# A change to a kernel

A Trainium2 kernel in raw Bass. Each change is traced through the code before it is run; then its result is given, and at the end why.

## The inputs

From the reference program:

~~~python
kernel_name = 'mk_macaron_d1_jaxref_r8_90f061'
~~~

The reference program's inputs, by name, type and shape:

~~~text
L0_attn_x: float32 [8, 1024, 128]
L0_attn_W_in: float32 [128, 772]
L0_attn_conv_w: float32 [512, 4]
L0_attn_conv_b: float32 [512]
L0_attn_dt_bias: float32 [4]
L0_attn_A_log: float32 [4]
L0_attn_D: float32 [4]
L0_attn_norm_w: float32 [256]
L0_attn_W_out: float32 [256, 128]
L0_ffn_router_w: float32 [8, 128]
L0_ffn_w_gate: float32 [8, 128, 256]
L0_ffn_w_up: float32 [8, 128, 256]
L0_ffn_w_down: float32 [8, 256, 128]
~~~

## The kernel

This version passes the check below. Parts that the changes do not touch are left out, as marked.

~~~python
import concourse.bass as bass
from concourse import mybir
from contextlib import ExitStack
P = 128
D = 128
BATCH, SEQ = 8, 1024
N = BATCH * SEQ
TILES = N // P
E = 8
H = 256
WROW = 4 * H + 4 * D
DOWN = 4 * H
LN_EPS = 1e-5
INNER = 2 * D
HEADS, HD = 4, 64
STATE = 128
# ... lines 17 to 20 left out
CT = SEQ // P
FLOOR = -110.0
SPARE = E // 2
# ... lines 24 to 34 left out
        self.index, self.first, self.tiles, self.pair, self.home = index, first, tiles, pair, home
# ... lines 36 to 39 left out
    out, first, pair = [], 0, 0
    for i, (n, home) in enumerate(zip(sizes, homes)):
        out.append(Group(i, first, n, pair, home))
        first, pair = out[-1].end, out[-1].pair_end
    return out
HOMES = (8, 16, 16, 24)
LAYER1 = groups_of((8, 16, 16, 24), (0, 1, 2, 3))
LAYER2 = groups_of((24, 16, 16, 8), (3, 1, 2, 0))
# ... lines 48 to 51 left out
    def __init__(self, eng, sem, base=0):
        self.eng, self.sem, self.base, self.n = eng, sem, base, 0
# ... lines 54 to 57 left out
def bc(ap, shape):
    return ap.broadcast_to(shape)
# ... lines 60 to 62 left out
def build(nc, io, out):
    ctx = ExitStack()
    with ctx:
        def sb(name, shape, dt=fp32):
            return ctx.enter_context(nc.sbuf_tensor(name, shape, dt))
        def sem(name):
            return ctx.enter_context(nc.semaphore(name))
# ... lines 70 to 75 left out
        x_sb = sb("x_sb", [P, TILES, D])
        xn_sb = sb("xn_sb", [P, TILES, D])
        ident = sb("ident", [P, P])
        before_bf = sb("before_bf", [P, P], bf16)
        ones_bf = sb("ones_bf", [P, P], bf16)
        upto = sb("upto", [P, P])
        after = sb("after", [P, P])
        ones = sb("ones", [P, P])
# ... lines 84 to 93 left out
        dt_bias = sb("dt_bias", [P, HEADS])
        neg_a = sb("neg_a", [P, HEADS])
        d_skip = sb("d_skip", [P, HEADS])
        SIDE = CH * SEQ + CT * ZW
        shared = sb("shared", [P, 2 * SIDE], f32r)
        w_res = shared[:, 0:E * WROW].rearrange("p (e f) -> p e f", e=E)
        w_dram = nc.dram_tensor("w_split", (E * P, WROW), fp32, kind="Internal").ap()
        xd_dram = [nc.dram_tensor(f"x_dispatched{h}", ((2 * (n + SPARE) - 1) * P, D), fp32, kind="Internal").ap()
                   for h, n in enumerate(HOMES)]
        yd_dram = [nc.dram_tensor(f"y_dispatched{h}", ((2 * (n + SPARE) - 1) * P, D), fp32, kind="Internal").ap()
                   for h, n in enumerate(HOMES)]
        def rsqrt(c, r, v, tmp):
            c(nc.vector.tensor_scalar(r.bitcast(i32), v.bitcast(i32), -0.5, float(0x5F3759DF), ALU.mult, ALU.add))
            for _ in range(3):
                c(nc.vector.tensor_tensor(tmp, r, r, ALU.mult))
                c(nc.vector.scalar_tensor_tensor(out=tmp, in0=tmp, scalar=-0.5, in1=v, op0=ALU.mult, op1=ALU.mult))
                c(nc.vector.scalar_tensor_tensor(out=r, in0=tmp, scalar=1.5, in1=r, op0=ALU.add, op1=ALU.mult))
# ... lines 111 to 116 stand in the diff
                self.st = sb("ln_stats", [P, CT, 6])
                self.mv = sb("ln_moments", [P, CT, 2])
                self.var = sb("ln_var", [P, CT])
# ... lines 120 to 125 stand in the diff
                for c in range(CT):
                    last = nc.vector.bn_aggr(self.mv[:, c, :], self.st[:, c, :])
# ... lines 128 to 143 stand in the diff
            def __init__(self, tb):
                self.w_in = tb("w_in", [D, ZW + CONV])
                self.cw = tb("conv_w_rows", [D, CONV_K, CONV])
                self.scaled = tb("w_scaled", [D, CONV])
                self.norm_w = tb("norm_w", [P, 2])
# ... lines 149 to 152 left out
            def load(self, sp):
                for to, of in ((self.w_in[:], io["W_in"]), (self.cw[:], io["conv_wT"].partition_broadcast(P)),
                               (conv_b[:], io["conv_bT"]), (w_out[:], io["W_out"].rearrange("(c p) d -> p c d", p=P)),
                               (self.norm_w[:], io["norm_wT"]), (dt_bias[:], io["dt_bias"].partition_broadcast(P)),
                               (neg_a[:], io["A_log"].partition_broadcast(P)), (d_skip[:], io["D"].partition_broadcast(P))):
# ... lines 158 to 176 left out
            def act_end(self, act):
                act.wait_ge(self.s_al, 1)
                nc.scalar.activation(neg_a[:], neg_a[:], ACT.Exp).then_inc(self.s_a, 1)
# ... lines 180 to 182 left out
        class Setup:
            def __init__(self):
                self.s_x = [sem(f"x_loaded{b}") for b in range(BATCH)]
# ... lines 186 to 202 left out
            def fill(self, sp, home):
                rows = 2 * (HOMES[home] + SPARE) * P
# ... lines 205 to 207 left out
                sp.dma_start(most, bc(zeros[:].unsqueeze(1), list(most.shape))).then_inc(self.s_fill[home], 16)
                sp.dma_start(rest, zeros[:, 0:3 * D]).then_inc(self.s_fill[home], 16)
            def high(self, act, e):
# ... lines 211 to 214 left out
                nc.scalar.activation(down[:, :, 0, :], down[:, :, 1, :].bitcast(fp32), ACT.Copy).then_inc(self.s_high, 1)
            def low(self, dve, e):
# ... lines 217 to 250 left out
        class Combine:
# ... lines 252 to 258 left out
            def wait_done(self, eng, tiles):
                eng.wait_ge(self.s_both, tiles + self.shift)
# ... lines 261 to 270 left out
            def dve(self, dve, t):
# ... lines 272 to 274 left out
                nc.vector.scalar_tensor_tensor(out=x_sb[:, t, :], in0=y[0][:], scalar=gate[:, 0, t:t + 1],
                                               in1=x_sb[:, t, :], op0=ALU.mult, op1=ALU.add).then_inc(self.s_one, 1)
                dve.wait_ge(self.s_one, n + 1)
                nc.vector.scalar_tensor_tensor(out=x_sb[:, t, :], in0=y[1][:], scalar=gate[:, 1, t:t + 1],
                                               in1=x_sb[:, t, :], op0=ALU.mult, op1=ALU.add).then_inc(self.s_both, 1)
        class Router:
            def __init__(self, tag, tb, groups):
# ... lines 282 to 307 left out
                self.s_xn = sem(f"{tag}_normed")
# ... lines 309 to 322 left out
            def stats(self, dve, c, tiles, first):
                for t in tiles:
                    last = nc.vector.bn_stats(self.st[:, t - first, :], x_sb[:, t, :])
                c(last)
            def moments(self, dve, c, first, n):
                for j in range(n):
                    last = nc.vector.bn_aggr(self.mv[:, j, :], self.st[:, j, :])
                c(last)
                self.factors(dve, c, first, n)
            def factors(self, dve, c, first, n):
                c(nc.vector.tensor_scalar(self.var[:, 0:n], self.mv[:, 0:n, 1], LN_EPS, None, ALU.add))
                need(dve, self.s_xn, first // 2)
                rsqrt(c, self.rstd[:, 0:n], self.var[:, 0:n], self.newton[:, 0:n])
                nc.vector.scalar_tensor_tensor(out=self.shift[:, 0:n], in0=self.mv[:, 0:n, 0], scalar=-1.0,
# ... lines 337 to 346 stand in the diff
                need(pe, self.s_xT, k - reused + 1)
                for j in range(2):
                    last = pe.transpose(ps[:, j * P:(j + 1) * P], xn_sb[:, 2 * k + j, :], ident[:])
                last.then_inc(self.s_tr, 1)
            def xT_copy(self, act, k, ps):
                need(act, self.s_lg, k - 3)
                act.wait_ge(self.s_tr, k + 1)
                nc.scalar.activation(self.xT[k % 4][:], ps, ACT.Copy).then_inc(self.s_xT, 1)
# ... lines 355 to 400 left out
            def bases(self, dve, c, g, ps, ps_total):
                n = g.tiles
                full = [P, n, E]
                at = self.at[:, 0:n, :]
# ... lines 405 to 417 left out
            def rows(self, dve, c, g):
                n = g.tiles
                tiles = slice(g.first, g.end)
                work, work2, at = self.work[:, 0:n, :], self.work2[:, 0:n], self.at[:, 0:n, :]
# ... lines 422 to 459 left out
        class Experts:
            def __init__(self, tag, tb, groups, router):
# ... lines 462 to 478 left out
                self.s_sg = sem(f"{tag}_silu")
# ... lines 480 to 485 left out
                self.s_y = sem(f"{tag}_out_rows")
# ... lines 487 to 490 left out
            def rows(self, dram, i):
                at = 2 * (i - self.group[i].pair) * P
                return dram[self.group[i].home][at:at + self.live(i) * P, :].rearrange("(j p) d -> p j d", p=P)
            def load(self, sp, i):
# ... lines 495 to 497 left out
                sp.dma_start(self.xr[i % XB][:, 0:self.live(i), :], self.rows(xd_dram, i)).then_inc(self.s_xr[i % XB], 16)
            def store(self, sp, i):
                sp.wait_ge(self.s_y, i + 1)
                need(sp, self.s_yo[i % 2], 16 * (i // 2))
                sp.dma_start(self.rows(yd_dram, i), self.yr[i % 2][:, 0:self.live(i), :]).then_inc(self.s_yo[i % 2], 16)
# ... lines 503 to 523 left out
            def gate_up(self, pe, i):
# ... lines 525 to 527 left out
                for u in range(self.live(i)):
                    w = self.weights(i, u)
                    to = b_gu[i % 2][:, u * 512:(u + 1) * 512]
                    high, low = self.xh[i % 3][:, u * P:(u + 1) * P], self.xl[i % 3][:, u * P:(u + 1) * P]
# ... lines 532 to 543 left out
            def down(self, pe, i):
                pe.wait_ge(self.s_hl, i + 1)
                need(pe, self.s_y, i)
                for u in range(self.live(i)):
                    w = self.weights(i, u)
                    to = b_dn[:, u * 2 * D:(u + 1) * 2 * D]
                    for c in range(2):
                        at = DOWN + c * 2 * D
# ... lines 552 to 554 left out
            def silu(self, act, i):
# ... lines 556 to 558 left out
                nc.scalar.activation(self.sg[i % 2][:, 0:n, :], b_gu[i % 2][:].rearrange("p (u f) -> p u f", u=2)[:, 0:n, 0:H],
                                     ACT.Silu).then_inc(self.s_sg, 1)
# ... lines 561 to 566 left out
            def x_high(self, act, i):
# ... lines 568 to 570 left out
                nc.scalar.activation(self.xh[i % 3][:, 0:n], b_x[:, 0:n], ACT.Copy).then_inc(self.s_xh, 1)
            def out_low(self, act, i):
# ... lines 573 to 575 left out
                nc.scalar.activation(self.yl[i % 2][:, 0:n, :], both[:, 0:n, 1, :], ACT.Copy).then_inc(self.s_ylow, 1)
            def hidden(self, dve, i):
                dve.wait_ge(self.s_sg, i + 1)
# ... lines 579 to 595 left out
            def out_rows(self, dve, i):
# ... lines 597 to 600 left out
                nc.vector.tensor_tensor(self.yr[i % 2][:, 0:n, :], both[:, 0:n, 0, :], self.yl[i % 2][:, 0:n, :], ALU.add
                                        ).then_inc(self.s_y, 1)
# ... lines 603 to 629 left out
        def mixer(tmp, r, s_w2, setup):
            def tb(name, shape, dt=fp32):
                return tmp.enter_context(nc.sbuf_tensor(name, shape, dt))
            combine = Combine(tb, 0, LAYER1)
            xTb = [tb("xT_high", [D, 4 + SEQ], f32r), tb("xT_low", [D, 4 + SEQ], f32r)]
            side = [shared[:, s * SIDE:(s + 1) * SIDE].bitcast(fp32) for s in range(2)]
            cT = [[side[s][:, k * SEQ:(k + 1) * SEQ] for k in range(CH)] for s in range(2)]
            zr = [side[s][:, CH * SEQ:].rearrange("p (c w) -> p c w", w=ZW) for s in range(2)]
            dt = [tb(f"dt{s}", [P, CT, HEADS]) for s in range(2)]
            da = [tb(f"da{s}", [P, CT, HEADS]) for s in range(2)]
# ... lines 640 to 647 stand in the diff
            mm = [tb(f"mix{i}", [P, HEADS, P]) for i in range(2)]
            xdt = [tb(f"x_dt{i}", [P, HEADS, HD]) for i in range(2)]
            xw = [tb(f"x_end{i}", [P, HEADS, HD]) for i in range(2)]
            xsd = [tb(f"x_skip{i}", [P, HEADS, HD]) for i in range(2)]
            state = tb("state", [STATE, HEADS, HD])
            y = [tb(f"y{i}", [P, HEADS, HD]) for i in range(2)]
            junk = tb("squares", [P, INNER])
            junk2 = tb("squares2", [P, D])
            yT = tb("yT", [P, INNER])
# ... lines 657 to 666 stand in the diff
            s_xl = sem("m_xT_low")
            s_cv = sem("m_conv")
            s_ce = sem("m_conv_copied")
            s_z = sem("m_z")
            s_zc = sem("m_z_copied")
# ... lines 672 to 675 left out
            s_da = sem("m_da")
            s_dm = sem("m_da_masked")
            s_xd = sem("m_x_skip")
            s_tk = sem("m_tokens_turned")
# ... lines 680 to 682 left out
            s_sg = sem("m_segments")
# ... lines 684 to 690 left out
            s_y = sem("m_y")
            s_yt = sem("m_y_turned")
            s_yc = sem("m_y_copied")
            s_o = sem("m_out")
            s_q1 = sem("m_ssq1")
# ... lines 696 to 708 stand in the diff
            SEND = [CT * g.end // CT + COUNTS + 1 for g in LAYER2[0:2]]
            FREE = TILES - 2 * CT + 5
            def turned_y(t):
                return b_up[:, INNER:] if t < FREE else b_acc[t % 2][:, 0:INNER]
            def since(t, b, stage):
                return t - (CT * (b + 1) + stage)
            def sends(t):
                for g in LAYER2[0:2]:
                    at = g.first + 2 * (t - SEND[g.index])
# ... lines 718 to 747 stand in the diff
                        for n in sends(t):
                            r.scatter(pool, GROUP_OF[n // CT], n)
                @block.sync
                def _(sp):
                    sp.wait_ge(setup.s_wst, 16 * E)
                    for half, done in ((0, TILES - CT), (1, TILES)):
                        sp.wait_ge(s_mid, done)
                        sp.wait_ge(s_y, done)
# ... lines 756 to 758 left out
                def _(pe):
                    def turn(b):
                        for h in range(2):
                            pe.wait_ge(norms.s_done, 2 * b + h + 1)
# ... lines 763 to 767 left out
                    def conv(b, g, first_tap=0, last_tap=CONV_K - 1):
# ... lines 769 to 775 left out
                        for tap in range(first_tap, last_tap + 1):
                            at = 1 + tap + 512 * h
# ... lines 778 to 782 left out
                    def zdt(b, c):
# ... lines 784 to 786 left out
                        at = 4 + P * c
                        for i, (x, w) in enumerate(((0, 0), (0, 1), (1, 0))):
                            last = pe.matmul(b_z[:, 0:ZW], xTb[x][:, at:at + P], wz[w][:], start=(i == 0), stop=(i == 2))
# ... lines 790 to 792 left out
                    def z_bank_free(pe):
                        if used[0]:
                            pe.wait_ge(s_zc, used[0])
                        if used[1]:
                            pe.wait_ge(s_q2, used[1])
# ... lines 798 to 801 left out
                    def front(t):
                        b, c = divmod(t, CT)
                        cols = slice(c * P, (c + 1) * P)
                        cs = cT[b % 2]
# ... lines 806 to 818 stand in the diff
                        pe.wait_ge(s_dm, t + 1)
                        pe.matmul(b_seg[:], after[:], dam[t % 2][:].rearrange("p h i -> p (h i)"), start=True,
                                  stop=True).then_inc(s_sg, 1)
                    def mid(t):
                        b, c = divmod(t, CT)
# ... lines 824 to 829 left out
                        if c:
                            pe.matmul(b_y[:, INNER:], cT[b % 2][3][:, c * P:(c + 1) * P],
                                      state[:].rearrange("p h d -> p (h d)"), start=True, stop=True)
                        pe.wait_ge(s_mm, t + 1)
                        for h in range(HEADS):
# ... lines 835 to 838 left out
                    def turn_y(t):
                        pe.wait_ge(s_y, t + 1)
                        if t < FREE:
                            pe.wait_ge(s_st, t + 1)
                        else:
                            pe.wait_ge(s_ce, 8 * B)
# ... lines 845 to 867 left out
                    for t in range(TILES):
                        b, c = divmod(t, CT)
                        more = b + 1 < B
# ... lines 871 to 912 left out
                def _(act):
                    def x_high(b):
                        for h in range(2):
# ... lines 916 to 919 left out
                            nc.scalar.activation(xTb[0][:, 4 + 512 * h:516 + 512 * h], b_acc[h][:], ACT.Copy).then_inc(s_xh, 1)
                    def conv_copy(b, g):
# ... lines 922 to 926 left out
                        nc.scalar.activation(cT[b % 2][k][:, 512 * h:512 * (h + 1)], b_acc[n % 2][:], ACT.Identity,
                                             bias=conv_b[:, k:k + 1]).then_inc(s_ce, 1)
                    def z_copy(b, c):
                        act.wait_ge(s_z, CT * b + c + 1)
                        nc.scalar.activation(zr[b % 2][:, c, :], b_z[:, 0:ZW], ACT.Copy).then_inc(s_zc, 1)
                    def silus(b):
# ... lines 933 to 935 left out
                        for k in (2, 3, 0, 1):
                            last = nc.scalar.activation(cT[b % 2][k][:], cT[b % 2][k][:], ACT.Silu)
                        last.then_inc(s_si, 1)
                        nc.scalar.activation(zr[b % 2][:, :, 0:INNER], zr[b % 2][:, :, 0:INNER], ACT.Silu).then_inc(s_sz, 1)
# ... lines 940 to 956 stand in the diff
                        act.wait_ge(s_yt, t + 1)
                        if t >= 1:
                            act.wait_ge(s_o, t)
                        nc.scalar.activation(yT[:], turned_y(t), ACT.Copy).then_inc(s_yc, 1)
# ... lines 961 to 964 left out
                        nc.scalar.activation(junk[:], y[t % 2][:].rearrange("p h d -> p (h d)"), ACT.Square,
                                             accum_out=ssq[t // CT % 2][:, t % CT:t % CT + 1]).then_inc(s_q1, 1)
                    def out_copy(t):
                        b, c = divmod(t, CT)
                        act.wait_ge(s_o, t + 1)
                        nc.scalar.activation(ob[b % 2][:, c, :], b_z[:, 0:D], ACT.Copy)
                        if t >= 1:
                            act.wait_ge(s_q2, t)
                        nc.scalar.activation(junk2[:], b_z[:, 0:D], ACT.Square,
                                             accum_out=ssq2[b % 2][:, c:c + 1]).then_inc(s_q2, 1)
                    x_high(0)
# ... lines 976 to 995 stand in the diff
                            y_copy(t - 1)
                        if more and c < ZSTEPS:
                            z_copy(b + 1, 2 * c)
                        for ahead, g in CONVS[c]:
                            if b + ahead < B:
# ... lines 1001 to 1003 left out
                        if more and c < ZSTEPS:
                            z_copy(b + 1, 2 * c + 1)
                        for q in range(ROUTED):
                            h = since(t, q, TURN)
                            if h in (0, 1):
                                act.wait_ge(r.s_tr, KS * q + 2 * h + 2)
# ... lines 1010 to 1022 stand in the diff
                    out_copy(TILES - 1)
                @block.vector
                def _(dve):
                    ch = Chain(dve, norms.s_chain, norms.chained)
                    rc = Chain(dve, r.s_ch)
                    def residual(t):
# ... lines 1029 to 1031 left out
                        norms.stats(ch, t)
                    def x_low(b):
                        for h in range(2):
                            dve.wait_ge(s_xh, 2 * b + h + 1)
                            cols = slice(4 + 512 * h, 516 + 512 * h)
                            nc.vector.tensor_tensor(xTb[1][:, cols], b_acc[h][:], xTb[0][:, cols].bitcast(fp32),
# ... lines 1038 to 1045 left out
                    def dt_end(b):
# ... lines 1047 to 1058 left out
                        nc.vector.tensor_scalar(da[b % 2][:], da[b % 2][:], FLOOR, None, ALU.max).then_inc(s_da, 1)
                        dve.wait_ge(s_da, b + 1)
                    def mix(t):
# ... lines 1062 to 1066 left out
                        nc.vector.tensor_tensor(gm[:], b_g[:, 0:P], upto[:], ALU.mult).then_inc(s_gm, 1)
# ... lines 1068 to 1070 left out
                        hd = [P, HEADS, HD]
                        nc.vector.tensor_tensor(xdt[i][:], tok[i][:, 0:INNER].rearrange("p (h d) -> p h d", d=HD),
                                                bc(dt[b % 2][:, c, :].unsqueeze(2), hd), ALU.mult).then_inc(s_x1, 1)
                        dve.wait_ge(s_eg, t + 1)
                        dve.wait_ge(s_gm, t + 1)
                        nc.vector.tensor_tensor(mm[i][:], seg[i][:], bc(gm[:].unsqueeze(1), [P, HEADS, P]), ALU.mult
                                                ).then_inc(s_mm, 1)
                        dve.wait_ge(s_x1, t + 1)
                        nc.vector.tensor_tensor(xw[i][:], xdt[i][:], bc(seg[i][:, :, P - 1:P], hd), ALU.mult).then_inc(s_xw, 1)
                    def after_mid(t):
                        b, c = divmod(t, CT)
                        i = t % 2
                        hd = [P, HEADS, HD]
# ... lines 1084 to 1090 stand in the diff
                        else:
                            nc.vector.tensor_copy(state[:], up).then_inc(s_st, 1)
                        if t >= 2:
                            dve.wait_ge(s_yt, t - 1)
# ... lines 1095 to 1101 stand in the diff
                            nc.vector.tensor_tensor(y[i][:], xsd[i][:], yd, ALU.add).then_inc(s_yd, 1)
                        dve.wait_ge(s_yd, t + 1)
                        dve.wait_ge(s_sz, b + 1)
# ... lines 1105 to 1126 stand in the diff
                    x_low(0)
                    for t in range(CT, 2 * CT):
                        residual(t)
                    norms.factors(dve, ch, 1)
                    x_low(1)
                    dt_raw(0)
                    dt_end(0)
                    for t in range(2 * CT, AHEAD):
                        residual(t)
                    mix(0)
                    for t in range(TILES):
                        b, c = divmod(t, CT)
                        if b + 1 < B and c == 4:
                            dt_raw(b + 1)
                        if t + 1 < TILES:
                            mix(t + 1)
                        if b + 2 < B and c == 5:
                            x_low(b + 2)
# ... lines 1145 to 1158 stand in the diff
                            for n in range(2):
# ... lines 1160 to 1167 stand in the diff
                                for k in range(2):
                                    r.choose(dve, rc, LAST_OF[q], k)
                                r.select(dve, rc, LAST_OF[q])
                            if since(t, q, COUNTS) == 0 and q in LAST_OF:
                                g = LAST_OF[q]
# ... lines 1173 to 1179 stand in the diff
        b_rx = b_r[:, 0:2 * P]
        def logits_at(g, k):
            at = R_LG + (2 * k - g.first) * E
            return b_r[:, at:at + 2 * E]
        def counts_at(g, bank=b_r):
            return bank[:, 0:g.tiles * E], bank[:, R_TOT:R_TOT + E]
        class Beside:
            def __init__(self, r, g, part, part_first, taken, start):
                self.r, self.g, self.part, self.part_first, self.taken, self.start = r, g, part, part_first, taken, start
                self.k0 = part_first // 2
                self.nk = g.end // 2 - self.k0
                self.chosen = start + self.nk
                self.placed = self.chosen + 2
                self.known = self.placed + 2
            def pe(self, pe, i):
                k = i - self.start
                if 0 <= k - 1 < self.nk:
                    self.r.logits(pe, self.k0 + k - 1, logits_at(self.g, self.k0 + k - 1), self.taken)
                if k == 0:
                    need(pe, self.r.s_lread, self.taken)
                    need(pe, self.r.s_cread, self.g.index)
                if 0 <= k < self.nk:
                    self.r.turn(pe, self.k0 + k, b_rx, 1)
                if i == self.placed:
                    self.r.counts(pe, self.g, *counts_at(self.g))
            def act(self, act, i):
                k = i - self.start
                if 0 <= k < self.nk:
                    self.r.xT_copy(act, self.k0 + k, b_rx)
                if 0 <= k + 1 < self.nk:
                    self.r.norm(act, self.k0 + k + 1, self.part, self.part_first)
            def dve(self, dve, c, i):
                if i == self.chosen:
                    n = self.g.end - self.part_first
                    at = (self.part_first - self.g.first) * E
                    self.r.take(dve, self.part_first, n, self.g.first, b_r[:, R_LG + at:R_LG + at + n * E], self.taken)
                    self.r.choose(dve, c, self.g, 0)
                if i == self.chosen + 1:
                    self.r.choose(dve, c, self.g, 1)
                    self.r.select(dve, c, self.g)
                if i == self.placed:
                    self.r.bases(dve, c, self.g, *counts_at(self.g))
                if i == self.placed + 1:
                    self.r.rows(dve, c, self.g)
                if i == self.known:
                    self.r.table(dve, c, self.g)
        def first_stage(tmp, mixer_weights, setup):
            def tb(name, shape, dt=fp32):
                return tmp.enter_context(nc.sbuf_tensor(f"f1_{name}", shape, dt))
# ... lines 1229 to 1231 left out
            beside = [Beside(r, LAYER1[2], 2, LAYER1[2].first, 2, 3), Beside(r, LAYER1[3], 3, LAYER1[3].first, 3, 18)]
# ... lines 1233 to 1246 left out
            with nc.Block() as block:
# ... lines 1248 to 1302 left out
                def _(act):
                    for g in LAYER1[0:2]:
                        for k in granules(g):
                            r.norm(act, k, g.index, g.first)
                        if g.index == 1:
                            for e in range(SOON_SPLIT):
                                setup.high(act, e)
                        for k in granules(g):
                            r.xT_copy(act, k, prologue_bank(k))
                    for e in range(SOON_SPLIT, E):
                        setup.high(act, e)
                    for i in range(-2, PAIRS + 2):
                        ex.act_step(act, i)
                        for s in beside:
                            s.act(act, i)
# ... lines 1318 to 1323 stand in the diff
                def _(dve):
                    c = Chain(dve, r.s_ch)
                    def loaded(g):
                        for b in range(g.first // CT, g.end // CT):
# ... lines 1328 to 1333 left out
                    def place(g):
                        r.bases(dve, c, g, *counts_at(g, first_banks[g.index]))
                        r.rows(dve, c, g)
# ... lines 1337 to 1352 left out
                    for i in range(-2, PAIRS + 2):
# ... lines 1354 to 1365 left out
                        if i == 14:
                            r.moments(dve, c, LAYER1[3].first, LAYER1[3].tiles)
# ... lines 1368 to 1376 left out
                    ln_chain = Chain(dve, norms.s_chain)
                    for t in range(CT):
                        norms.stats(ln_chain, t)
                    norms.factors(dve, ln_chain, 0)
                    norms.chained = ln_chain.n
                    mixer_weights.dve_end(dve)
        def last_stage(tmp, r, ex):
            combine = Combine(lambda name, shape, dt=fp32: tmp.enter_context(nc.sbuf_tensor(f"f2_{name}", shape, dt)), 1, LAYER2)
            s_out = sem("out_stored")
            last = LAYER2[3]
            beside = [Beside(r, LAYER2[2], BATCH - 2, CT * (BATCH - 2), BATCH - 2, 2),
                      Beside(r, last, BATCH - 1, last.first, BATCH - 1, 10)]
            SIGMOID = beside[1].known
            GATES = SIGMOID + 1
            LAG = 8
            SETTLED = 5
            def combined(i):
                at, done = 0, []
                for n in range(i + 1):
                    done = []
                    if at < TILES and n >= LAYER2_END[at] + SETTLED:
                        done = [at]
                        at += 1
                return done, at
            LAYER2_END = [g.pair_end for g in LAYER2 for _ in range(g.tiles)]
            with nc.Block() as block:
                @block.sync
                def _(sp):
# ... lines 1405 to 1409 left out
                    for b in range(BATCH):
                        combine.wait_done(sp, CT * (b + 1))
                        sp.dma_start(out[b * SEQ:(b + 1) * SEQ, :].rearrange("(t p) d -> p t d", p=P),
                                     x_sb[:, CT * b:CT * b + CT, :]).then_inc(s_out, 16)
                    sp.wait_ge(s_out, 16 * BATCH)
# ... lines 1415 to 1462 left out
        with ExitStack() as tmp:
            r2 = Router("r2", lambda name, shape, dt=fp32: tmp.enter_context(nc.sbuf_tensor(f"r2_{name}", shape, dt)), LAYER2)
# ... lines 1465 to 1491 left out
~~~

## The check

Each version is built for the chip and then run in the instruction-level simulator with its race detector on. The run must end, and the outputs must be finite and agree with the reference within bounds. A version can fail by a data race, a semaphore race, a deadlock, NaN or inf, wrong values, a read of memory that it has not written, or a refusal by the build. The simulator fills memory that was never written with NaN and refuses most reads of bytes that still belong to an earlier tile.

## Change 1, to the kernel above

~~~diff
--- before.py
+++ after.py
@@ -111,6 +111,7 @@
         class Norms:
             s_factors = sem("ln_factors")
             s_done = sem("ln_done")
+            s_plus = sem("ln_residual")
             s_chain = sem("ln_chain")
             chained = 0
             def __init__(self):
@@ -120,6 +121,7 @@
                 self.tmp = sb("ln_newton", [P, CT])
                 self.rstd = sb("ln_rstd", [P, CT])
                 self.shift = sb("ln_shift", [P, CT])
+                self.more = sb("ln_rstd_and_one", [P, CT])
             def stats(self, chain, t):
                 chain(nc.vector.bn_stats(self.st[:, t % CT, :], x_sb[:, t, :]))
             def factors(self, dve, chain, b):
@@ -128,16 +130,26 @@
                 chain(last)
                 chain(nc.vector.tensor_scalar(self.var[:], self.mv[:, :, 1], LN_EPS, None, ALU.add))
                 if b:
-                    dve.wait_ge(self.s_done, 2 * b)
+                    dve.wait_ge(self.s_plus, 2 * b)
                 rsqrt(chain, self.rstd[:], self.var[:], self.tmp[:])
+                chain(nc.vector.tensor_scalar(self.more[:], self.rstd[:], 1.0, None, ALU.add))
                 nc.vector.scalar_tensor_tensor(out=self.shift[:], in0=self.mv[:, :, 0], scalar=-1.0, in1=self.rstd[:],
                                                op0=ALU.mult, op1=ALU.mult).then_inc(self.s_factors, 1)
-            def act(self, act, b, h):
-                act.wait_ge(self.s_factors, b + 1)
+            def act(self, act, b, h, rstd=None, shift=None):
+                rstd = self.rstd[:] if rstd is None else rstd
+                shift = self.shift[:] if shift is None else shift
                 for c in range(4 * h, 4 * h + 4):
                     last = nc.scalar.activation(xn_sb[:, CT * b + c, :], x_sb[:, CT * b + c, :], ACT.Identity,
-                                                bias=self.shift[:, c:c + 1], scale=self.rstd[:, c:c + 1])
+                                                bias=shift[:, c:c + 1], scale=rstd[:, c:c + 1])
                 last.then_inc(self.s_done, 1)
+            def plus(self, act, b, h, more=None, shift=None):
+                more = self.more[:] if more is None else more
+                shift = self.shift[:] if shift is None else shift
+                act.wait_ge(self.s_done, 2 * b + 2)
+                for c in range(4 * h, 4 * h + 4):
+                    last = nc.scalar.activation(x_sb[:, CT * b + c, :], x_sb[:, CT * b + c, :], ACT.Identity,
+                                                bias=shift[:, c:c + 1], scale=more[:, c:c + 1])
+                last.then_inc(self.s_plus, 1)
         norms = Norms()
         class MixerWeights:
             STEPS = CONV_K + 2
@@ -337,10 +349,12 @@
                                                in1=self.rstd[:, 0:n], op0=ALU.mult, op1=ALU.mult).then_inc(self.s_ms, 1)
             def norm(self, act, k, part, first):
                 act.wait_ge(self.s_ms, part + 1)
+                self.normed(act, k, first, self.rstd[:], self.shift[:])
+            def normed(self, act, k, first, rstd, shift):
                 for t in (2 * k, 2 * k + 1):
                     j = t - first
                     last = nc.scalar.activation(xn_sb[:, t, :], x_sb[:, t, :], ACT.Identity,
-                                                bias=self.shift[:, j:j + 1], scale=self.rstd[:, j:j + 1])
+                                                bias=shift[:, j:j + 1], scale=rstd[:, j:j + 1])
                 last.then_inc(self.s_xn, 1)
             def turn(self, pe, k, ps, reused):
                 pe.wait_ge(self.s_xn, k + 1)
@@ -640,8 +654,8 @@
             e1 = tb("softplus_e", [P, CT, HEADS])
             e2 = tb("softplus_s", [P, CT, HEADS])
             e3 = tb("softplus_q", [P, CT, HEADS])
-            tok = [tb(f"tok{i}", [P, INNER + STATE + 2 * HEADS]) for i in range(2)]
-            exs = [tb(f"chunk_decay{i}", [P, 2 * HEADS]) for i in range(3)]
+            tok = [tb(f"tok{i}", [P, INNER + STATE]) for i in range(2)]
+            exs = [tb(f"chunk_decay{i}", [P, 2, CT, HEADS]) for i in range(2)]
             dam = [tb(f"da_masked{i}", [P, HEADS, P]) for i in range(2)]
             seg = [tb(f"decay{i}", [P, HEADS, P]) for i in range(2)]
             gm = tb("g_masked", [P, P])
@@ -657,10 +671,13 @@
             ob = [tb(f"out_rows{s}", [P, CT, D]) for s in range(2)]
             ssq = [tb(f"ssq{s}", [P, CT]) for s in range(2)]
             ssq2 = [tb(f"ssq2{s}", [P, CT]) for s in range(2)]
-            tn = tb("newton", [P, CT])
-            var2 = tb("rms_var", [P, CT])
+            tn = tb("newton", [P, 3 * CT])
+            var3 = tb("factor_var", [P, 3 * CT])
+            rstd3 = tb("factor_rstd", [P, 3 * CT])
+            mv2 = tb("factor_moments", [P, 2 * CT, 2])
+            shift2 = tb("factor_shift", [P, 2 * CT])
+            rstd_one = tb("factor_rstd_and_one", [P, CT])
             stmp = tb("state_decayed", [STATE, HEADS, HD])
-            r2 = tb("r2", [P, CT])
             b_acc, b_z, b_seg, b_g, b_tok, b_y, b_up = banks[0:2], banks[2], banks[3], banks[4], banks[5], banks[6], banks[7]
             s_tr = sem("m_turned")
             s_xh = sem("m_xT_high")
@@ -696,13 +713,14 @@
             s_q2 = sem("m_ssq2")
             s_x2 = sem("m_new_x")
             s_zz = sem("m_pad")
+            s_fac = sem("m_factors")
             B = BATCH
             groups = [(k, h) for h in range(2) for k in range(CH)]
             CONVS = [[(1, 3)], [(1, 4)], [(1, 5)], [(1, 6)], [(1, 7)], [], [(2, 0), (2, 1)], [(2, 2)]]
             EARLY = (2, 0)
             ZSTEPS = CT // 2
             ROUTED = BATCH - 1
-            STATS, MOMENTS, NORM, TURN, LOGITS, CHOOSE, COUNTS = (6, 7), 8, 9, 10, 12, 14, 15
+            STATS, MOMENTS, NORM, TURN, LOGITS, CHOOSE, COUNTS = (6, 7), 9, 10, 11, 13, 14, 15
             LAST_OF = {g.end // CT - 1: g for g in LAYER2}
             GROUP_OF = [g for g in LAYER2 for _ in range(g.tiles // CT)]
             KS = CT // 2
@@ -718,30 +736,21 @@
                     if g.first <= at < g.end:
                         return range(at, at + 2)
                 return range(0)
-            AHEAD = 2 * CT + 4
+            AHEAD = 2 * CT + 6
             with nc.Block() as block:
                 @block.gpsimd
                 def _(pool):
                     nc.gpsimd.memset(xTb[0][:, 0:4].bitcast(fp32), 0.0).then_inc(s_zz, 1)
                     nc.gpsimd.memset(xTb[1][:, 0:4].bitcast(fp32), 0.0).then_inc(s_zz, 1)
-                    def mask(t):
-                        b, c = divmod(t, CT)
-                        pool.wait_ge(s_da, b + 1)
-                        if t >= 2:
-                            pool.wait_ge(s_sg, t - 1)
-                        nc.gpsimd.tensor_tensor(dam[t % 2][:], bc(da[b % 2][:, c, :].unsqueeze(2), [P, HEADS, P]),
-                                                bc(upto[:].unsqueeze(1), [P, HEADS, P]), ALU.mult).then_inc(s_dm, 1)
                     def skip(t):
                         pool.wait_ge(s_tc, t + 1)
                         if t >= 2:
                             pool.wait_ge(s_y, t - 1)
                         nc.gpsimd.tensor_tensor(xsd[t % 2][:], tok[t % 2][:, 0:INNER].rearrange("p (h d) -> p h d", d=HD),
                                                 bc(d_skip[:].unsqueeze(2), [P, HEADS, HD]), ALU.mult).then_inc(s_xd, 1)
-                    mask(0)
                     skip(0)
                     for t in range(TILES):
                         if t + 1 < TILES:
-                            mask(t + 1)
                             skip(t + 1)
                         if SOON <= t + AHEAD + 2 < TILES:
                             combine.pool(pool, t + AHEAD + 2)
@@ -806,13 +815,15 @@
                         pe.wait_ge(s_si, b + 1)
                         if t >= 1:
                             pe.wait_ge(s_eg, t)
+                        pe.wait_ge(s_da, b + 1)
                         for j, k in enumerate((0, 1, 2)):
-                            pe.transpose(b_tok[:, j * P:(j + 1) * P], cs[k][:, cols], ident[:])
-                        pe.wait_ge(s_da, b + 1)
-                        at = INNER + STATE
-                        pe.matmul(b_tok[:, at:at + HEADS], upto[:], da[b % 2][:, c, :], start=True, stop=True)
-                        pe.matmul(b_tok[:, at + HEADS:at + 2 * HEADS], ones[:], da[b % 2][:, c, :], start=True,
-                                  stop=True).then_inc(s_tk, 1)
+                            last = pe.transpose(b_tok[:, j * P:(j + 1) * P], cs[k][:, cols], ident[:])
+                        if c == 0:
+                            every = da[b % 2][:].rearrange("p c h -> p (c h)")
+                            at, n = INNER + STATE, CT * HEADS
+                            pe.matmul(b_tok[:, at:at + n], upto[:], every, start=True, stop=True)
+                            last = pe.matmul(b_tok[:, at + n:at + 2 * n], ones[:], every, start=True, stop=True)
+                        last.then_inc(s_tk, 1)
                         g_bank_free(pe)
                         pe.matmul(b_g[:, 0:P], cs[2][:, cols], cs[3][:, cols], start=True, stop=True).then_inc(s_g, 1)
                         g_read[0] = (s_gm, t + 1)
@@ -940,17 +951,28 @@
                     def dt_exp(b):
                         act.wait_ge(s_d0, b + 1)
                         nc.scalar.activation(e2[:], e1[:], ACT.Exp, scale=-1.0).then_inc(s_d1, 1)
+                    def mask(t):
+                        b, c = divmod(t, CT)
+                        act.wait_ge(s_da, b + 1)
+                        if t >= 2:
+                            act.wait_ge(s_sg, t - 1)
+                        for h in range(HEADS):
+                            last = nc.scalar.activation(dam[t % 2][:, h, :], upto[:], ACT.Copy, scale=da[b % 2][:, c, h:h + 1])
+                        last.then_inc(s_dm, 1)
                     def front(t):
                         i = t % 2
+                        b, c = divmod(t, CT)
                         act.wait_ge(s_tk, t + 1)
                         if t >= 2:
                             act.wait_ge(s_mid, t - 1)
                             act.wait_ge(s_xd, t - 1)
                         n = INNER + STATE
                         nc.scalar.activation(tok[i][:, 0:n], b_tok[:, 0:n], ACT.Copy).then_inc(s_tc, 1)
-                        if t >= 3:
-                            act.wait_ge(s_y, t - 2)
-                        nc.scalar.activation(exs[t % 3][:], b_tok[:, n:n + 2 * HEADS], ACT.Exp)
+                        if c == 0:
+                            if b >= 2:
+                                act.wait_ge(s_y, CT * (b - 1))
+                            nc.scalar.activation(exs[b % 2][:].rearrange("p k c h -> p (k c h)"),
+                                                 b_tok[:, n:n + 2 * CT * HEADS], ACT.Exp)
                         act.wait_ge(s_sg, t + 1)
                         nc.scalar.activation(seg[i][:].rearrange("p h i -> p (h i)"), b_seg[:], ACT.Exp).then_inc(s_eg, 1)
                     def y_copy(t):
@@ -976,20 +998,29 @@
                     for g in range(8):
                         conv_copy(0, g)
                         z_copy(0, g)
+                        if g in (2, 3):
+                            norms.plus(act, 0, g - 2)
                         if g in (4, 5):
+                            act.wait_ge(norms.s_factors, 2)
                             norms.act(act, 1, g - 4)
                     x_high(1)
                     dt_exp(0)
                     silus(0)
+                    mask(0)
+                    mask(1)
                     conv_copy(1, 0)
                     conv_copy(1, 1)
                     front(0)
+                    for h in range(2):
+                        norms.plus(act, 1, h)
                     conv_copy(1, 2)
                     for t in range(TILES):
                         b, c = divmod(t, CT)
                         more = b + 1 < B
                         if t + 1 < TILES:
                             front(t + 1)
+                        if t + 2 < TILES:
+                            mask(t + 2)
                         if b + 2 < B and c == 5:
                             x_high(b + 2)
                         if t >= 1:
@@ -1010,13 +1041,16 @@
                                 for n in range(2):
                                     r.xT_copy(act, KS * q + 2 * h + n, b_g[:, n * 2 * P:(n + 1) * 2 * P])
                             if since(t, q, NORM) == 0:
+                                act.wait_ge(s_fac, q + 3)
                                 for n in range(KS):
-                                    r.norm(act, KS * q + n, q, CT * q)
+                                    r.normed(act, KS * q + n, CT * q, rstd3[:, 2 * CT:], shift2[:, CT:])
                         if more and c == 4:
                             dt_exp(b + 1)
-                        if b + 2 < B and c == 4:
-                            norms.act(act, b + 2, 0)
-                            norms.act(act, b + 2, 1)
+                        if b + 2 < B and c in (3, 4):
+                            act.wait_ge(s_fac, b + 1)
+                            norms.act(act, b + 2, c - 3, rstd3[:, CT:2 * CT], shift2[:, 0:CT])
+                        if b + 2 < B and c in (6, 7):
+                            norms.plus(act, b + 2, c - 6, rstd_one[:], shift2[:, 0:CT])
                         if more and c == 5:
                             silus(b + 1)
                     y_copy(TILES - 1)
@@ -1084,7 +1118,7 @@
                         up = b_up[:, 0:INNER].rearrange("p (h d) -> p h d", d=HD)
                         yd, yo = (b_y[:, n * INNER:(n + 1) * INNER].rearrange("p (h d) -> p h d", d=HD) for n in range(2))
                         if c:
-                            ch(nc.vector.tensor_tensor(stmp[:], state[:], bc(exs[t % 3][:, HEADS:].unsqueeze(2), hd), ALU.mult))
+                            ch(nc.vector.tensor_tensor(stmp[:], state[:], bc(exs[b % 2][:, 1, c, :].unsqueeze(2), hd), ALU.mult))
                         dve.wait_ge(s_mid, t + 1)
                         if c:
                             nc.vector.tensor_tensor(state[:], stmp[:], up, ALU.add).then_inc(s_st, 1)
@@ -1095,7 +1129,7 @@
                             dve.wait_ge(s_q1, t - 1)
                         dve.wait_ge(s_xd, t + 1)
                         if c:
-                            ch(nc.vector.tensor_tensor(y[i][:], yo, bc(exs[t % 3][:, 0:HEADS].unsqueeze(2), hd), ALU.mult))
+                            ch(nc.vector.tensor_tensor(y[i][:], yo, bc(exs[b % 2][:, 0, c, :].unsqueeze(2), hd), ALU.mult))
                             ch(nc.vector.tensor_tensor(y[i][:], y[i][:], xsd[i][:], ALU.add))
                             nc.vector.tensor_tensor(y[i][:], y[i][:], yd, ALU.add).then_inc(s_yd, 1)
                         else:
@@ -1105,22 +1139,40 @@
                         nc.vector.tensor_tensor(y[i][:], y[i][:], zr[b % 2][:, c, 0:INNER].rearrange("p (h d) -> p h d", d=HD),
                                                 ALU.mult).then_inc(s_y, 1)
                         dve.wait_ge(s_st, t + 1)
-                    def finish_scale(b):
-                        s = b % 2
-                        dve.wait_ge(s_q2, CT * b + CT)
-                        ch(nc.vector.tensor_scalar(var2[:], ssq[s][:], 1.0 / INNER, LN_EPS, ALU.mult, ALU.add))
-                        ch(nc.vector.tensor_scalar(tn[:], ssq2[s][:], 1.0 / D, None, ALU.mult))
-                        ch(nc.vector.scalar_tensor_tensor(out=var2[:], in0=var2[:], scalar=LN_EPS, in1=tn[:],
-                                                          op0=ALU.mult, op1=ALU.add))
-                        rsqrt(ch, r2[:], var2[:], tn[:])
-                    def add_normed(b):
-                        dve.wait_ge(norms.s_done, 2 * b + 2)
-                        rows = slice(CT * b, CT * b + CT)
-                        ch(nc.vector.tensor_tensor(x_sb[:, rows, :], x_sb[:, rows, :], xn_sb[:, rows, :], ALU.add))
+                    def factors(b):
+                        s = (b - 1) % 2
+                        low, high = (0 if b else CT), (2 * CT if b < 2 else 3 * CT)
+                        if b == B:
+                            high = CT
+                        if b:
+                            dve.wait_ge(s_q2, CT * b)
+                            ch(nc.vector.tensor_scalar(var3[:, 0:CT], ssq[s][:], 1.0 / INNER, LN_EPS, ALU.mult, ALU.add))
+                            ch(nc.vector.tensor_scalar(tn[:, 0:CT], ssq2[s][:], 1.0 / D, None, ALU.mult))
+                            ch(nc.vector.scalar_tensor_tensor(out=var3[:, 0:CT], in0=var3[:, 0:CT], scalar=LN_EPS,
+                                                              in1=tn[:, 0:CT], op0=ALU.mult, op1=ALU.add))
+                        if b + 2 < B:
+                            dve.wait_ge(norms.s_plus, 2 * b + 4)
+                            for c in range(CT):
+                                last = nc.vector.bn_aggr(mv2[:, c, :], norms.st[:, c, :])
+                            ch(last)
+                        if 2 <= b < B:
+                            dve.wait_ge(r.s_xn, KS * (b - 2))
+                            for c in range(CT):
+                                last = nc.vector.bn_aggr(mv2[:, CT + c, :], r.st[:, c, :])
+                            ch(last)
+                        if b < B:
+                            ch(nc.vector.tensor_scalar(var3[:, CT:high], mv2[:, 0:high - CT, 1], LN_EPS, None, ALU.add))
+                        rsqrt(ch, rstd3[:, low:high], var3[:, low:high], tn[:, low:high])
+                        if b + 2 < B:
+                            ch(nc.vector.tensor_scalar(rstd_one[:], rstd3[:, CT:2 * CT], 1.0, None, ALU.add))
+                        if b < B:
+                            nc.vector.scalar_tensor_tensor(out=shift2[:, 0:high - CT], in0=mv2[:, 0:high - CT, 0], scalar=-1.0,
+                                                           in1=rstd3[:, CT:high], op0=ALU.mult, op1=ALU.mult).then_inc(s_fac, 1)
                     def finish_rows(b):
+                        dve.wait_ge(norms.s_plus, 2 * b + 2)
                         for c in range(CT):
                             last = nc.vector.scalar_tensor_tensor(out=x_sb[:, CT * b + c, :], in0=ob[b % 2][:, c, :],
-                                                                  scalar=r2[:, c:c + 1], in1=x_sb[:, CT * b + c, :],
+                                                                  scalar=rstd3[:, c:c + 1], in1=x_sb[:, CT * b + c, :],
                                                                   op0=ALU.mult, op1=ALU.add)
                         last.then_inc(s_x2, 1)
                         dve.wait_ge(s_x2, b + 1)
@@ -1145,14 +1197,10 @@
                         after_mid(t)
                         if t + AHEAD < TILES:
                             residual(t + AHEAD)
-                        if c == 6:
-                            add_normed(b)
-                        if b >= 1 and c == 1:
-                            finish_scale(b - 1)
+                        if c == 1:
+                            factors(b)
                         if b >= 1 and c == 2:
                             finish_rows(b - 1)
-                        if b + 2 < B and c == 3:
-                            norms.factors(dve, ch, b + 2)
                         if b + 1 < B and c == 5:
                             dt_end(b + 1)
                         for q in range(ROUTED):
@@ -1160,8 +1208,6 @@
                                 if since(t, q, STATS[n]) == 0:
                                     at = CT * q + 4 * n
                                     r.stats(dve, rc, range(at, at + 4), CT * q)
-                            if since(t, q, MOMENTS) == 0:
-                                r.moments(dve, rc, CT * q, CT)
                             if since(t, q, LOGITS) == 0:
                                 r.take(dve, CT * q, CT, GROUP_OF[q].first, b_g[:, 0:CT * E], q)
                             if since(t, q, CHOOSE) == 0 and q in LAST_OF:
@@ -1173,7 +1219,7 @@
                                 r.bases(dve, rc, g, b_g[:, 0:g.tiles * E], b_g[:, 384:384 + E])
                                 r.rows(dve, rc, g)
                                 r.table(dve, rc, g)
-                    finish_scale(B - 1)
+                    factors(B)
                     finish_rows(B - 1)
                     r.chained = rc.n
         R_LG, R_TOT = 2 * P, 2 * P + MOST * E
@@ -1318,6 +1364,7 @@
                         if i == SIGMOID:
                             r.sigmoid(act)
                     mixer_weights.act_end(act)
+                    act.wait_ge(norms.s_factors, 1)
                     for h in range(2):
                         norms.act(act, 0, h)
                 @block.vector
~~~

### Trace

1. The hunks, in the diff's order.
 - Norms: new semaphore `s_plus`, new tile `more`. `factors` waits on `s_plus`. `act` loses its `s_factors` wait. New `plus` rewrites `x_sb` on ScalarE.
 - Router: `norm` keeps its `s_ms` wait and delegates to the new `normed`, which has no such wait.
 - Mixer tiles: `tok` narrows, `exs` becomes two `[P, 2, CT, HEADS]`, and `var3`, `rstd3`, `mv2`, `shift2`, `rstd_one` are new.
 - `s_fac` is new; MOMENTS, NORM, TURN and LOGITS each move one later; AHEAD goes from 20 to 22.
 - gpsimd loses `mask`; ScalarE gains it, with waits on `s_da` and `s_sg`.
 - PE `front`: both decay matmuls run once per batch into `b_tok`.
 - ACT: `exs` is read once per batch, `plus` calls are added, and `norms.act` is split over c = 3, 4.
 - DVE: `finish_scale`, `add_normed`, `norms.factors(b + 2)` and the routed `r.moments` call go; `factors(b)` comes.
 - First stage: an explicit `s_factors` wait precedes `norms.act`.

2. Does `plus` read `more` after it is written? `factors` chains `more` before the instruction that increments `s_factors`. ACT waits for that value before `norms.act(0)` and again (value 2) before batch 1; `plus(0, h)` follows on the same queue. Overwriting for batch 1 waits `s_plus >= 2`, which both halves of `plus(0)` supply. `more` and `shift` are safe.

3. Can batch 2's statistics be complete in `factors(0)`? With AHEAD = 22 the prologue covers tiles 16..21. At t = 0 tile 22 follows and at t = 1 tile 23, and only then does `factors(0)` run, since c == 1 comes after `residual`. At t = 9 the residual is 31, the end of batch 3. Tile 24, at t = 2, overwrites slot 0 after the chained `bn_aggr`. The counts agree. Whether tiles 22 and 23 are gathered depends on `SOON`, whose line is left out, as is the early gather; no verdict rests on it.

4. `mask` on ScalarE: does it overwrite `dam` early or wait for something behind itself? `mask(t + 2)` waits `s_sg >= t + 1`, and `front(t + 1)` has already waited for `t + 2`. The first values, `mask(0)` and `mask(1)`, wait `s_da >= 1`, given by `dt_end(0)`, whose `dt_exp(0)` stands earlier on ACT. At t = 6, `mask(8)` needs `s_da >= 2`. `dt_end(1)` runs on DVE at c == 5, after `dt_exp(1)` at ACT's c == 4. No cycle is seen. The operands are SBUF tiles with a `[P, 1]` scale, a form the Trainium skill's ScalarE page gives for ACTIVATE.

5. `b_tok`: the last column used is 256 + 128 + 2 × 32 = 448 fp32, within the 512 of a bank. The matmul into columns 384..447 clears written-bits but not the transposed data, as the PSUM page of the Trainium skill states, and nothing accumulates there. `exs[b % 2]` is rewritten after `s_y >= CT * (b - 1)`, hence after its readers in batch b − 2. That closes it.

6. `factors(b)` against ACT's readers. For b = 2, `s_plus >= 8` covers `plus(3)`, which reads `shift2[:, 0:CT]` and `rstd_one` at t = 14 and 15, and `s_xn >= 0` is vacuous since nothing routed has read yet. For b = 3, `s_xn >= 4` covers `normed` of q = 0 at t = 18. For b = 6 there is no `s_plus` wait, yet `shift2[:, 0:CT]` is rewritten; `plus(7, 1)` read it at t = 47. The wait `s_q2 >= 48` needs `out_copy(47)`, later on ACT's queue, which the Trainium skill calls strict FIFO. `finish_rows(5)` only comes at t = 50, but the `s_q2` wait orders this.

7. `normed` for q waits `s_fac >= q + 3`. `factors(q + 2)` is the (q + 3)th incrementer, at t = 8q + 17; NORM is at t = 8q + 18. For q = 0 these are 17 and 18; for q = 5, 57 and 58. For q = 6, NORM would be t = 66, past TILES − 1 = 63, so batch 6 is normalised outside the mixer, as before (t = 65 at the old constant).

8. The removed `r.moments(dve, rc, CT * q, CT)` takes an increment with it. `Router.moments` calls `factors`, whose last instruction ends `.then_inc(self.s_ms, 1)`. Before, MOMENTS = 8 gave t = 8q + 16: q = 0 at 16, q = 3 at 40, q = 5 at 56, and q = 6 at 64, never reached. The old mixer therefore left this router's `s_ms` at 6. The new mixer's `factors(b)` increments `s_fac`, not `s_ms`, so it leaves `s_ms` at 0.

9. Does anything still wait on `s_ms` by absolute batch number? `last_stage` builds `Beside(r, LAYER2[2], BATCH - 2, CT * (BATCH - 2), BATCH - 2, 2)` and `Beside(r, last, BATCH - 1, ...)`. `Beside.act` calls `self.r.norm(act, self.k0 + k + 1, self.part, self.part_first)`, and `norm` keeps `act.wait_ge(self.s_ms, part + 1)`. For the first object `k0 = 48 // 2 = 24` and `nk = 56 // 2 - 24 = 4`, so its norms run from i = 1, waiting for `s_ms >= 7`. The second waits for 8.

10. Could it be a different router, or an unchanged source of increments? The mixer receives `r` and routes LAYER2 groups through it; `r2` is the Router built over LAYER2, and the last stage continues its counts (parts 6 and 7, `taken` 6 and 7). In the passing version 6 increments plus the two remaining parts reach 7 and 8 exactly. The last stage's DVE lines are left out, but the diff does not alter them; two parts remain there, so about 2 increments are available, not 7. The first stage's like waits use parts 0..3 of LAYER1 and still have their increments, as `r.moments(... LAYER1[3] ...)` shows there.

11. Consequence: ACT in the last stage halts at its first `Beside` norm. `s_xn` for granule 24 never comes, so `turn` on PE waits for ever, and the experts' ACT steps behind the halt never run. No clear or other increment of `s_ms` is printed.

12. Weighing: the mixer's new accesses of steps 6 and 7 close on `s_plus`, `s_fac`, `s_xn` and `s_q2`. The gather depth rests on a line not printed and would also end in a hang if wrong. The `s_ms` shortfall (2 of 7) holds on every schedule. The forecast is a deadlock in the last stage.

Verdict before the run: it deadlocks (chance of passing: 5 in 100).

### Result

The version deadlocked.

~~~text
DeadlockException: Deadlock detected!
simulate(): machine quiescent with 7 timeline(s) still parked — deadlock:
  Core 0: ACT waits for DVE, DVE waits for ACT.
  Core 0: ACT is stuck at I-27754 (Activation, kernel.py:356): r2_moments (Sem177) is 1 and must be >= 7. DVE I-28827 (TensorScalarPtr, kernel.py:348) would add 1, but comes 70 instructions after I-28715, where DVE is stuck. What has yet to be added would bring it only to 2.
  Core 0: DVE is stuck at I-28715 (EventSemaphore, just before kernel.py:595): e2_silu (Sem239) is 2 and must be >= 3. ACT I-27758 (Activation, kernel.py:573) would add 1, but comes 3 instructions after I-27754, where ACT is stuck; 77 more instructions would add to it.
  Core 0: PE is stuck at I-21515 (EventSemaphore, just before kernel.py:363): r2_normed (Sem178) is 24 and must be >= 25. ACT I-27755 (Activation, kernel.py:356) would add 1, but comes 1 instruction after I-27754, where ACT is stuck; 7 more instructions would add to it.
  Core 0: SP is stuck at I-20212 (DMACopy, kernel.py:516): e2_out_rows (Sem246) is 0 and must be >= 1. DVE I-28723 (TensorTensor, kernel.py:615) would add 1, but comes 5 instructions after I-28715, where DVE is stuck; 79 more instructions would add to it.
  Core 0: PL is stuck at I-20623 (EventSemaphore, just before kernel.py:468): r2_rows_known (Sem188) is 2 and must be >= 3. DVE I-28906 (TensorCopy, kernel.py:439) would add 1, but comes 117 instructions after I-28715, where DVE is stuck; 1 more instruction would add to it.
~~~

## Trying a fix

Steps 8 to 10 found it: r2_moments (s_ms) is 1, must be >= 7, and can reach only 2. Mixer batches now count on s_fac, so the two remaining parts must be 0 and 1. Renumbering them restores the match without bringing back the removed r.moments work.

~~~diff
--- before.py
+++ after.py
@@ -1432,6 +1432,6 @@
             s_out = sem("out_stored")
             last = LAYER2[3]
-            beside = [Beside(r, LAYER2[2], BATCH - 2, CT * (BATCH - 2), BATCH - 2, 2),
-                      Beside(r, last, BATCH - 1, last.first, BATCH - 1, 10)]
+            beside = [Beside(r, LAYER2[2], 0, CT * (BATCH - 2), BATCH - 2, 2),
+                      Beside(r, last, 1, last.first, BATCH - 1, 10)]
             SIGMOID = beside[1].known
             GATES = SIGMOID + 1
~~~

The norms now wait for s_ms >= 1 and >= 2, which the two remaining moments supply. The second increment follows the wait for s_xn >= 28, so all norms of the first part precede it. In the printed Beside, part feeds only this wait, and taken keeps its absolute counts. A left-out use of part, or wrong values that the deadlock hid, remain possible but unlikely, since the mixer ran through. Chance of passing: 88 in 100.

The patched version passed the check.

The run confirms that waits for 1 and 2 are met, with no race reported and the values within bounds; the patched version was not run on a chip. The patch cures the fault: each norm waits for the moments it reads, and it takes back no part of the change. The parts need not be 0 and 1, as the try says they must: six increments of `s_ms` put back in the mixer would also make the counts match. That left-out lines do not use `part` was an assumption, marked as such.

## Why change 1 failed

The rule that decides, from code and message, is that a wait which the remaining increments cannot meet never ends. Before the change, the six increments from the mixer's `r.moments` calls kept the absolute part numbers of the last stage in step with `s_ms`.

A chip would hang too (not run): the Trainium skill's page on debugging hangs lists unsatisfiable semaphore waits as a cause.

The trace in hindsight. The forecast was right, and steps 8 to 10 decided it. The message confirms their shortfall, and the granule of step 11 matches as well.

One item of step 1 is worded wrongly: ACT writes `exs` once per batch, from `b_tok`, and DVE reads it in every tile with c above 0.

The estimate of two increments in the last stage rested on left-out DVE lines, and the message settles it. The doubt about the gather depth and `SOON` was left open: the failing run reached the last stage without hanging there, and the patched version passes with the same depth.

To carry over. When a change removes a call that increments a semaphore, find every later wait on it that uses an absolute count, in other stages too, and recount the increments that remain.
